# A change to a kernel

A Trainium2 kernel in Tile for eight cores. Each change is traced through the code before it is run; then its result is given, and at the end why.

## The inputs

From the reference program:

~~~python
kernel_name = 'mk_adj_resnorm_d1_adj_r2_d9d0b1'
_drawn_inputs = setup_float32
def setup_float32(seed: int=0):
    np.random.seed(seed)
    _w = jnp.asarray
    def _rec_inputs():
        import jax
        import jax.numpy as jnp
        _gk = jax.random.key(0)
        x = -0.0005207 + 1.001 * jax.random.normal(jax.random.fold_in(_gk, 1), (8192, 128), jnp.float32)
        _a = jax.random.bernoulli(jax.random.fold_in(_gk, 2), 0.000488281, (8192, 8192))
        _a = jnp.logical_or(_a, jnp.swapaxes(_a, -1, -2))
        _a = jnp.logical_or(_a, jnp.eye(8192, dtype=bool))
        _af = _a.astype(jnp.float32)
        adj = _af
        return (x, adj)
    x, adj = _rec_inputs()
    def _L0_gnn_setup():
        import jax, jax.numpy as jnp
        import numpy as np
        NEG_INF = -9000000000000000.0
        NEG_SLOPE = 0.2
        key = jax.random.key(0)
        k1, k2, k3, k4 = jax.random.split(key, 4)
        N, d_in, d_out = (4096, 128, 128)
        x = jax.random.normal(k1, (N, d_in), dtype=jnp.float32)
        adj = jax.random.randint(k2, (N, N), 0, 2).astype(jnp.float32)
        W = jax.random.normal(k3, (d_in, d_out), dtype=jnp.float32) * (1.0 / np.sqrt(d_in))
        a = jax.random.normal(k4, (2 * d_out,), dtype=jnp.float32) * (1.0 / np.sqrt(2 * d_out))
        return {'x': x, 'adj': adj, 'W': W, 'a': a}
    _L0_gnn_all = _L0_gnn_setup()
    _L0_gnn_in = {k: v for k, v in _L0_gnn_all.items() if k in ('W', 'a')}
    del _L0_gnn_all
    return {'x': x, 'adj': adj, 'L0_gnn_W': _L0_gnn_in['W'], 'L0_gnn_a': _L0_gnn_in['a']}
def setup_float32(seed=0):
    import zlib
    import numpy as np
    out = dict(_drawn_inputs(seed))
    spreads = {}
    factors = {}
    for name, (base, spread) in spreads.items():
        noise = np.random.default_rng([zlib.crc32(name.encode()), seed]).standard_normal(out[name].shape)
        drawn = base * np.exp(spread * noise) if base else spread * noise
        out[name] = jnp.asarray(drawn.astype(out[name].dtype))
    for name, factor in factors.items():
        out[name] = (out[name] * factor).astype(out[name].dtype)
    return out
def setup_inputs():
    return {k: jnp.asarray(v).astype(jnp.bfloat16) for k, v in setup_float32(0).items()}
~~~

## The kernel

This version passes the check below.

~~~python
from concourse import bass, mybir
BF = mybir.dt.bfloat16
F32 = mybir.dt.float32
Alu = mybir.AluOpType
Act = mybir.ActivationFunctionType
AX = mybir.AxisListType
N = 8192
D = 128
R = 1024
NT = N // 128
RT = R // 128
G = 32
def input_shard_spec():
    return {"adj": (("core_a", "core_b", "hbm"), None)}
def kernel(tc, ins, outs):
    nc = tc.nc
    x, adj, W, a = ins["x"], ins["adj"], ins["L0_gnn_W"], ins["L0_gnn_a"]
    out = outs[0]
    with (
        tc.sbuf_pool(name="const", bufs=1) as cp,
        tc.sbuf_pool(name="adjp", bufs=3) as ap_,
        tc.sbuf_pool(name="work", bufs=3) as wp,
    ):
        w_sb = cp.tile([128, D], BF, name="w_sb")
        a_sb = cp.tile([128, 2, D], BF, name="a_sb")
        XC = 4
        x_all = []
        for c in range(XC):
            xt = cp.tile([128, G // XC, 2, D], BF, name=f"x_all{c}")
            rows = N // XC
            nc.sync.dma_start(
                out=xt[:],
                in_=x[c * rows:(c + 1) * rows, :].rearrange("(g p e) d -> p g e d", p=128, e=2),
            )
            x_all.append(xt)
        nc.scalar.dma_start(out=w_sb[:], in_=W[:, :])
        nc.scalar.dma_start(out=a_sb[:], in_=a[:].rearrange("(o k d) -> o k d", o=1, k=2).to_broadcast([128, 2, D]))
        pid = nc.gpsimd.partition_id()
        x_own = cp.tile([128, RT, D], BF, name="x_own")
        nc.gpsimd.dma_start(out=x_own[:], in_=x[bass.ds(pid * R, R), :].rearrange("(p t) d -> p t d", t=RT))
        adjd = cp.tile([128, RT], BF, name="adjd")
        flat = adj[:, :].flatten()
        nc.gpsimd.dma_start(
            out=adjd[:],
            in_=flat[bass.ds(pid * R, R, N + 1)].rearrange("(p t) -> p t", t=RT),
        )
        JC = 1024
        CP = JC // 256
        adj_v = adj[:, :].rearrange("(p t) j -> p t j", t=RT)
        adj_t = []
        def load_adj(c):
            at = ap_.tile([128, RT, JC], BF, name="at")
            nc.sync.dma_start(out=at[:], in_=adj_v[:, :, c * JC:(c + 1) * JC])
            adj_t.append(at)
        zero = cp.tile([128, 512], BF, name="zero")
        nc.vector.memset(zero[:], 0.0)
        eps = cp.tile([128, 1], F32, name="eps")
        nc.vector.memset(eps[:], 1e-5)
        ident_f = cp.tile([128, 128], F32, name="ident_f")
        nc.gpsimd.memset(ident_f[:], 1.0)
        nc.gpsimd.affine_select(out=ident_f[:], in_=ident_f[:], pattern=[[-1, 128]], compare_op=Alu.is_equal,
                                fill=0.0, base=0, channel_multiplier=1)
        ident = cp.tile([128, 128], BF, name="ident")
        nc.vector.tensor_copy(ident[:], ident_f[:])
        ones2 = cp.tile([2, 128], F32, name="ones2")
        nc.vector.memset(ones2[:], 1.0)
        every = cp.tile([128, 8, RT, D], BF, name="every")
        nc.gpsimd.memset(every[:], 0.0)
        rec = cp.tile([128, D + 1], F32, name="rec")
        nc.gpsimd.tensor_copy(rec[:, 0:D - 1], ident_f[:, 0:D - 1])
        nc.gpsimd.tensor_scalar(rec[:, D - 1:D], ident_f[:, D - 1:D], 1.0, None, Alu.subtract)
        nc.gpsimd.tensor_copy(rec[:, D:D + 1], ident_f[:, D - 1:D])
        prod = cp.tile([128, 2, D], F32, name="prod")
        wa = cp.tile([128, 2], F32, name="wa")
        for k in range(2):
            nc.vector.tensor_tensor(prod[:, k, :], a_sb[:, k, :], w_sb[:], Alu.mult)
        nc.vector.tensor_reduce(out=wa[:], in_=prod[:], axis=AX.X, op=Alu.add)
        wa4 = cp.tile([128, 4], BF, name="wa4")
        wlo = cp.tile([128, 2], F32, name="wlo")
        nc.vector.tensor_copy(wa4[:, 0:2], wa[:])
        nc.vector.tensor_tensor(wlo[:], wa[:], wa4[:, 0:2], Alu.subtract)
        nc.vector.tensor_copy(wa4[:, 2:4], wlo[:])
        wsb = cp.tile([128, 2, 128], BF, name="wsb")
        for k in range(2):
            nc.vector.tensor_scalar(wsb[:, k, :], zero[:, 0:128], wa4[:, 2 * k:2 * k + 1], None, Alu.add)
        wmean = cp.tile([128, 1], F32, name="wmean")
        nc.vector.tensor_reduce(out=wmean[:], in_=w_sb[:], axis=AX.X, op=Alu.add)
        nc.vector.tensor_scalar(wmean[:], wmean[:], -1.0 / D, None, Alu.mult)
        wc = cp.tile([128, D], BF, name="wc")
        nc.vector.tensor_scalar(wc[:], w_sb[:], wmean[:], None, Alu.add)
        xT = cp.tile([128, NT + RT, 128], BF, name="xT")
        xw = cp.tile([128, NT + RT, D], BF, name="xw")
        nc.gpsimd.memset(xw[:, :, D - 1:D], 1.0)
        tcol = cp.tile([128, NT], F32, name="tcol")
        scol = cp.tile([128, RT, 2], F32, name="scol")
        rb = cp.tile([128, 2, 512], BF, name="rb")
        b_col = cp.tile([128, NT], F32, name="b_col")
        c_col = cp.tile([128, NT], F32, name="c_col")
        mx = cp.tile([128, 2], F32, name="mx")
        tm = cp.tile([128, 4], F32, name="tm")
        dfix = cp.tile([128, RT], F32, name="dfix")
        def xtile(n):
            if n >= NT:
                return x_own[:, n - NT, :]
            g, e = n // 2, n % 2
            return x_all[g // (G // XC)][:, g % (G // XC), e, :]
        with tc.psum_pool(name="ph", bufs=1) as php:
            sc = php.tile([128, NT + RT, 4], F32, name="sc")
            sbc = php.tile([128, 2, 512], F32, name="sbc")
            for k in range(10):
                nc.tensor.matmul(sbc[:, k % 2, :], zero[:, 0:128], zero[:], start=True, stop=True)
            order = list(range(NT)) + list(range(NT, NT + RT))
            NB = (NT + RT) // 8
            def stage_t(blk):
                pt = php.tile([128, 8, 128], BF, name="pt", bufs=2)
                for k in range(8):
                    nc.tensor.transpose(pt[:, k, :], xtile(blk * 8 + k), ident[:])
                if blk % 3 == 2:
                    nc.scalar.copy(xT[:, blk * 8:blk * 8 + 8, :], pt[:])
                else:
                    nc.vector.tensor_copy(xT[:, blk * 8:blk * 8 + 8, :], pt[:])
            def stage_s(blk):
                for k in range(8):
                    n = blk * 8 + k
                    nc.tensor.matmul(sc[:, n, :], xT[:, n, :], wa4[:], start=True, stop=True)
            def stage_w(hb):
                pw = php.tile([128, 4, D], F32, name="pw", bufs=2)
                for k in range(4):
                    nc.tensor.matmul(pw[:, k, :], xT[:, hb * 4 + k, :], wc[:], start=True, stop=True)
                if hb % 3 == 2:
                    nc.vector.tensor_copy(xw[:, hb * 4:hb * 4 + 4, 0:D - 1], pw[:, :, 0:D - 1])
                else:
                    nc.scalar.copy(xw[:, hb * 4:hb * 4 + 4, 0:D - 1], pw[:, :, 0:D - 1])
            for blk in range(NB):
                stage_t(blk)
                if blk == 0:
                    load_adj(0)
                if blk >= 1:
                    stage_s(blk - 1)
                if blk >= 3:
                    stage_w(blk - 3)
            stage_s(NB - 1)
            for h in range(2):
                for k in range(2):
                    nc.tensor.matmul(sbc[:, h, :], wsb[:, k, :], xT[:, NT:NT + RT, h * 64:(h + 1) * 64],
                                     start=k == 0, stop=k == 1)
            sc_sb = cp.tile([128, NT + RT, 4], F32, name="sc_sb")
            nc.vector.tensor_copy(sc_sb[:], sc[:])
            nc.vector.tensor_tensor(tcol[:], sc_sb[:, 0:NT, 1], sc_sb[:, 0:NT, 3], Alu.add)
            nc.vector.tensor_reduce(out=mx[:, 0:1], in_=tcol[:], axis=AX.X, op=Alu.max)
            nc.vector.tensor_reduce(out=mx[:, 1:2], in_=tcol[:], axis=AX.X, op=Alu.min, negate=True)
            mm = php.tile([128, 256], F32, name="mm")
            nc.tensor.transpose(mm[0:2, 0:128], mx[:], ident_f[:])
            m2 = cp.tile([2, 1], F32, name="m2")
            nc.vector.tensor_reduce(out=m2[:], in_=mm[0:2, 0:128], axis=AX.X, op=Alu.max)
            m2d = cp.tile([2, 2], F32, name="m2d")
            nc.vector.tensor_scalar(m2d[:], ident_f[0:2, 0:2], m2[:], None, Alu.mult)
            nc.tensor.matmul(mm[:, 128:130], ones2[:], m2d[:], start=True, stop=True)
            nc.vector.tensor_scalar(tm[:, 2:3], mm[:, 128:129], -0.8, None, Alu.mult)
            nc.vector.tensor_scalar(tm[:, 3:4], mm[:, 128:129], -0.2, None, Alu.mult)
            nc.vector.tensor_copy(tm[:, 0:2], mm[:, 128:130])
            nc.scalar.activation(b_col[:], tcol[:], Act.Exp, bias=tm[:, 2:3], scale=0.8)
            for h in range(2):
                nc.scalar.activation(rb[:, h, :], sbc[:, h, :], Act.Exp, bias=tm[:, 2:3], scale=-0.8)
                nc.vector.tensor_scalar(rb[:, h, :], rb[:, h, :], 1.0, None, Alu.min)
            nc.scalar.activation(c_col[:], tcol[:], Act.Exp, bias=tm[:, 3:4], scale=0.2)
            for hb in range((NB - 3), 2 * NB):
                stage_w(hb)
        nc.vector.tensor_tensor(scol[:], sc_sb[:, NT:NT + RT, 0:2], sc_sb[:, NT:NT + RT, 2:4], Alu.add)
        ro = cp.tile([128, RT], F32, name="ro")
        bo = cp.tile([128, RT], F32, name="bo")
        cown = cp.tile([128, RT], F32, name="cown")
        nc.scalar.activation(ro[:], scol[:, :, 0], Act.Exp, bias=tm[:, 2:3], scale=-0.8)
        nc.scalar.activation(bo[:], scol[:, :, 1], Act.Exp, bias=tm[:, 2:3], scale=0.8)
        nc.scalar.activation(cown[:], scol[:, :, 1], Act.Exp, bias=tm[:, 3:4], scale=0.2)
        nc.vector.tensor_scalar(ro[:], ro[:], 1.0, None, Alu.min)
        nc.vector.tensor_tensor(bo[:], bo[:], ro[:], Alu.max)
        nc.vector.tensor_tensor(bo[:], bo[:], cown[:], Alu.mult)
        nod = cp.tile([128, RT], F32, name="nod")
        nc.vector.tensor_scalar(nod[:], adjd[:], 0.0, None, Alu.is_le)
        nc.vector.tensor_tensor(dfix[:], bo[:], nod[:], Alu.mult)
        y_all = cp.tile([128, RT, D], BF, name="y_all")
        dg = cp.tile([128, RT, 128], BF, name="dg")
        POOL_PAIRS = {g for g in range(2, G - 4) if g % 8 in (2, 5, 7)}
        with tc.psum_pool(name="pm", bufs=1, reuse_waits="tile") as pmp:
            pts, pTs = {}, {}
            def stage_tr(g):
                if g % CP == 0 and g > 0:
                    load_adj(g // CP)
                at = adj_t[g // CP]
                j0 = (g % CP) * 256
                pt = pmp.tile([128, 2, 2, RT, 64], BF, name="pta", bufs=3)
                for e in range(2):
                    for t in range(RT):
                        for h in range(2):
                            q = slice(h * 64, (h + 1) * 64)
                            nc.tensor.transpose(pt[:, h, e, t, :], at[q, t, j0 + e:j0 + 256:2], ident[q, q])
                pts[g] = pt
            def stage_ew(g):
                gt = wp.tile([128, 2, 2, 512], BF, name="gt", bufs=4)
                for e in range(2):
                    n = 2 * g + e
                    nc.vector.tensor_scalar(gt[:, :, e, :], rb[:], b_col[:, n:n + 1], c_col[:, n:n + 1], Alu.max, Alu.mult)
                pT = wp.tile([128, 2, 2, 512], BF, name="pT", bufs=6)
                f = lambda ap: ap.rearrange("p h e r -> p (h e r)")
                pin = pts[g][:].rearrange("p h e t q -> p (h e t q)")
                if g in POOL_PAIRS:
                    av = wp.tile([128, 2048], BF, name="av", bufs=2)
                    nc.scalar.copy(av[:], pin)
                    nc.gpsimd.tensor_tensor(f(pT[:]), av[:], f(gt[:]), Alu.mult)
                else:
                    nc.vector.tensor_tensor(f(pT[:]), pin, f(gt[:]), Alu.mult)
                pTs[g] = pT
            zT = pmp.tile([128, 2, 512], F32, name="zT")
            done = []
            def stage_mm(g):
                for e in range(2):
                    for h in range(2):
                        nc.tensor.matmul(zT[:, h, :], xw[:, 2 * g + e, :], pTs[g][:, h, e, :],
                                         start=(not done and e == 0), stop=(len(done) == G - 1 and e == 1))
                done.append(g)
                if len(done) == 6:
                    for t in range(RT):
                        nc.scalar.activation(dg[:, t, :], ident[:], Act.Copy, scale=dfix[:, t:t + 1])
                        for h in range(2):
                            nc.tensor.matmul(zT[:, h, t * 64:(t + 1) * 64], xw[:, NT + t, :],
                                             dg[:, t, h * 64:(h + 1) * 64],
                                             start=False, stop=False, skip_group_check=True)
            sched = []
            for b in range(G // 2 + 3):
                for g in (2 * b, 2 * b + 1):
                    if g < G:
                        stage_tr(g)
                        stage_ew(g)
                for g in range(G):
                    lag = 3 if g in POOL_PAIRS else 1
                    if g // 2 + lag == b:
                        stage_mm(g)
            zs = cp.tile([128, RT, 2, 64], F32, name="zs")
            zv = zT[:].rearrange("p h (t q) -> p h t q", q=64)
            nc.scalar.copy(zs[:, :, 0, :], zv[:, 0])
            nc.vector.tensor_copy(zs[:, :, 1, :], zv[:, 1])
            v = cp.tile([128, RT, D], F32, name="v")
            st = cp.tile([128, RT, 6], F32, name="st")
            ag = cp.tile([128, RT, 2], F32, name="ag")
            rs = cp.tile([128, RT], F32, name="rs")
            rstd = cp.tile([128, RT], F32, name="rstd")
            PC = 2
            for c in range(RT // PC):
                ts_ = slice(c * PC, (c + 1) * PC)
                for t in range(c * PC, (c + 1) * PC):
                    ph = pmp.tile([128, D + 1], F32, name="pta", bufs=3)
                    nc.tensor.matmul(ph[:], zs[:, t, :, :].rearrange("p h q -> p (h q)"), rec[:], start=True, stop=True)
                    nc.vector.reciprocal(rs[:, t:t + 1], ph[:, D:D + 1])
                    nc.vector.scalar_tensor_tensor(v[:, t, :], ph[:, 0:D], rs[:, t:t + 1], x_own[:, t, :], Alu.mult, Alu.add)
                    nc.vector.bn_stats(st[:, t, :], v[:, t, :])
                    nc.vector.bn_aggr(ag[:, t, :], st[:, t, :])
                nc.scalar.activation(rstd[:, ts_], ag[:, ts_, 1], Act.Sqrt, bias=eps[:])
                nc.vector.reciprocal(rstd[:, ts_], rstd[:, ts_])
                for t in range(c * PC, (c + 1) * PC):
                    nc.vector.tensor_scalar(y_all[:, t, :], v[:, t, :], ag[:, t, 0:1], rstd[:, t:t + 1], Alu.subtract, Alu.mult)
        NP = RT // PC
        out_v = out[:, :].rearrange("(r p t) d -> p r t d", r=8, p=128)
        with tc.collective(replica_groups=[list(range(8))], shared_outs=[every[:]], sems=NP) as cc:
            for c in range(NP):
                ts_ = slice(c * PC, (c + 1) * PC)
                inc = cc.remote_dma_broadcast_einops(
                    every[:, :, ts_, :].rearrange("p r t d -> p r (t d)"), y_all[:, ts_, :].rearrange("p t d -> p (t d)"),
                    remote_sem=cc.sems[c], repeat="R p f -> S p R f")
                cc.wait_inc(cc.sems[c], inc, acquire=[every[:, :, ts_, :]])
                nc.sync.dma_start(out=out_v[:, :, ts_, :], in_=every[:, :, ts_, :])
~~~

## The check

Each version is built for the chip and then run in the instruction-level simulator with its race detector on. The run must end, and the outputs must be finite and agree with the reference within bounds. A version can fail by a data race, a semaphore race, a deadlock, NaN or inf, wrong values, a read of memory that it has not written, or a refusal by the build. The simulator fills memory that was never written with NaN and refuses most reads of bytes that still belong to an earlier tile. Tile gives a tile its slot at its first write; tiles of one tag take their slots in the order in which the code first writes them, while other ready work may be reordered; a deadlock over slots is found when the kernel is built.

## Change 1, to the kernel above

~~~diff
--- before.py
+++ after.py
@@ -11,39 +11,22 @@
 RT = R // 128
 G = 32
 def input_shard_spec():
-    return {"adj": (("core_a", "core_b", "hbm"), None)}
+    return {"adj": (("core_a", "core_b", "hbm"), None), "x": (("core_a", "core_b", "hbm"), None)}
 def kernel(tc, ins, outs):
     nc = tc.nc
     x, adj, W, a = ins["x"], ins["adj"], ins["L0_gnn_W"], ins["L0_gnn_a"]
     out = outs[0]
     with (
         tc.sbuf_pool(name="const", bufs=1) as cp,
-        tc.sbuf_pool(name="adjp", bufs=3) as ap_,
+        tc.sbuf_pool(name="adjp", bufs=5) as ap_,
         tc.sbuf_pool(name="work", bufs=3) as wp,
     ):
+        x_own = cp.tile([128, RT, D], BF, name="x_own")
         w_sb = cp.tile([128, D], BF, name="w_sb")
         a_sb = cp.tile([128, 2, D], BF, name="a_sb")
-        XC = 4
-        x_all = []
-        for c in range(XC):
-            xt = cp.tile([128, G // XC, 2, D], BF, name=f"x_all{c}")
-            rows = N // XC
-            nc.sync.dma_start(
-                out=xt[:],
-                in_=x[c * rows:(c + 1) * rows, :].rearrange("(g p e) d -> p g e d", p=128, e=2),
-            )
-            x_all.append(xt)
+        nc.sync.dma_start(out=x_own[:], in_=x[:, :].rearrange("(p t) d -> p t d", t=RT))
         nc.scalar.dma_start(out=w_sb[:], in_=W[:, :])
         nc.scalar.dma_start(out=a_sb[:], in_=a[:].rearrange("(o k d) -> o k d", o=1, k=2).to_broadcast([128, 2, D]))
-        pid = nc.gpsimd.partition_id()
-        x_own = cp.tile([128, RT, D], BF, name="x_own")
-        nc.gpsimd.dma_start(out=x_own[:], in_=x[bass.ds(pid * R, R), :].rearrange("(p t) d -> p t d", t=RT))
-        adjd = cp.tile([128, RT], BF, name="adjd")
-        flat = adj[:, :].flatten()
-        nc.gpsimd.dma_start(
-            out=adjd[:],
-            in_=flat[bass.ds(pid * R, R, N + 1)].rearrange("(p t) -> p t", t=RT),
-        )
         JC = 1024
         CP = JC // 256
         adj_v = adj[:, :].rearrange("(p t) j -> p t j", t=RT)
@@ -52,20 +35,21 @@
             at = ap_.tile([128, RT, JC], BF, name="at")
             nc.sync.dma_start(out=at[:], in_=adj_v[:, :, c * JC:(c + 1) * JC])
             adj_t.append(at)
+        ident = cp.tile([128, 128], BF, name="ident")
+        nc.gpsimd.memset(ident[:], 1.0)
+        nc.gpsimd.affine_select(out=ident[:], in_=ident[:], pattern=[[-1, 128]], compare_op=Alu.is_equal,
+                                fill=0.0, base=0, channel_multiplier=1)
         zero = cp.tile([128, 512], BF, name="zero")
         nc.vector.memset(zero[:], 0.0)
+        xw_own = cp.tile([128, RT, D], BF, name="xw_own")
+        nc.vector.memset(xw_own[:, :, D - 1:D], 1.0)
+        ones1 = cp.tile([1, 128], F32, name="ones1")
+        nc.vector.memset(ones1[:], 1.0)
         eps = cp.tile([128, 1], F32, name="eps")
         nc.vector.memset(eps[:], 1e-5)
         ident_f = cp.tile([128, 128], F32, name="ident_f")
-        nc.gpsimd.memset(ident_f[:], 1.0)
-        nc.gpsimd.affine_select(out=ident_f[:], in_=ident_f[:], pattern=[[-1, 128]], compare_op=Alu.is_equal,
-                                fill=0.0, base=0, channel_multiplier=1)
-        ident = cp.tile([128, 128], BF, name="ident")
-        nc.vector.tensor_copy(ident[:], ident_f[:])
-        ones2 = cp.tile([2, 128], F32, name="ones2")
-        nc.vector.memset(ones2[:], 1.0)
+        nc.vector.tensor_copy(ident_f[:], ident[:])
         every = cp.tile([128, 8, RT, D], BF, name="every")
-        nc.gpsimd.memset(every[:], 0.0)
         rec = cp.tile([128, D + 1], F32, name="rec")
         nc.gpsimd.tensor_copy(rec[:, 0:D - 1], ident_f[:, 0:D - 1])
         nc.gpsimd.tensor_scalar(rec[:, D - 1:D], ident_f[:, D - 1:D], 1.0, None, Alu.subtract)
@@ -81,112 +65,113 @@
         nc.vector.tensor_tensor(wlo[:], wa[:], wa4[:, 0:2], Alu.subtract)
         nc.vector.tensor_copy(wa4[:, 2:4], wlo[:])
         wsb = cp.tile([128, 2, 128], BF, name="wsb")
-        for k in range(2):
-            nc.vector.tensor_scalar(wsb[:, k, :], zero[:, 0:128], wa4[:, 2 * k:2 * k + 1], None, Alu.add)
         wmean = cp.tile([128, 1], F32, name="wmean")
-        nc.vector.tensor_reduce(out=wmean[:], in_=w_sb[:], axis=AX.X, op=Alu.add)
-        nc.vector.tensor_scalar(wmean[:], wmean[:], -1.0 / D, None, Alu.mult)
         wc = cp.tile([128, D], BF, name="wc")
-        nc.vector.tensor_scalar(wc[:], w_sb[:], wmean[:], None, Alu.add)
-        xT = cp.tile([128, NT + RT, 128], BF, name="xT")
-        xw = cp.tile([128, NT + RT, D], BF, name="xw")
-        nc.gpsimd.memset(xw[:, :, D - 1:D], 1.0)
-        tcol = cp.tile([128, NT], F32, name="tcol")
-        scol = cp.tile([128, RT, 2], F32, name="scol")
+        xT = cp.tile([128, 2, 64, RT], BF, name="xT")
+        xTn = xT[:].rearrange("d h q t -> d (h q t)").rearrange("d (n m) -> d n m", n=RT)
+        xw = cp.tile([128, 8, RT, D], BF, name="xw")
+        t_own = cp.tile([128, RT], F32, name="t_own")
+        tcol = cp.tile([128, 8, RT], F32, name="tcol")
+        s_own = cp.tile([128, RT], F32, name="s_own")
+        ts0 = cp.tile([128, RT, 4], F32, name="ts0")
         rb = cp.tile([128, 2, 512], BF, name="rb")
         b_col = cp.tile([128, NT], F32, name="b_col")
         c_col = cp.tile([128, NT], F32, name="c_col")
-        mx = cp.tile([128, 2], F32, name="mx")
         tm = cp.tile([128, 4], F32, name="tm")
         dfix = cp.tile([128, RT], F32, name="dfix")
-        def xtile(n):
-            if n >= NT:
-                return x_own[:, n - NT, :]
-            g, e = n // 2, n % 2
-            return x_all[g // (G // XC)][:, g % (G // XC), e, :]
+        y_all = cp.tile([128, RT, D], BF, name="y_all")
+        LIM = 30.0
+        LOGK = -40.0
+        RMAX = 2.0 ** 35
         with tc.psum_pool(name="ph", bufs=1) as php:
-            sc = php.tile([128, NT + RT, 4], F32, name="sc")
+            sc = php.tile([128, RT, 4], F32, name="sc")
             sbc = php.tile([128, 2, 512], F32, name="sbc")
             for k in range(10):
                 nc.tensor.matmul(sbc[:, k % 2, :], zero[:, 0:128], zero[:], start=True, stop=True)
-            order = list(range(NT)) + list(range(NT, NT + RT))
-            NB = (NT + RT) // 8
-            def stage_t(blk):
-                pt = php.tile([128, 8, 128], BF, name="pt", bufs=2)
-                for k in range(8):
-                    nc.tensor.transpose(pt[:, k, :], xtile(blk * 8 + k), ident[:])
-                if blk % 3 == 2:
-                    nc.scalar.copy(xT[:, blk * 8:blk * 8 + 8, :], pt[:])
-                else:
-                    nc.vector.tensor_copy(xT[:, blk * 8:blk * 8 + 8, :], pt[:])
-            def stage_s(blk):
-                for k in range(8):
-                    n = blk * 8 + k
-                    nc.tensor.matmul(sc[:, n, :], xT[:, n, :], wa4[:], start=True, stop=True)
-            def stage_w(hb):
+            pt = php.tile([128, 2, 4, 128], BF, name="pt")
+            for h in range(2):
+                for k in range(4):
+                    nc.tensor.transpose(pt[:, h, k, :], x_own[:, h * 4 + k, :], ident[:])
+            xTo = xT[:].rearrange("d h q t -> d t (h q)")
+            nc.vector.tensor_copy(xTo[:, 0:4, :], pt[:, 0])
+            nc.scalar.copy(xTo[:, 4:8, :], pt[:, 1])
+            for n in range(RT):
+                nc.tensor.matmul(sc[:, n, :], xTn[:, n], wa4[:], start=True, stop=True)
+            nc.vector.tensor_copy(ts0[:], sc[:])
+            nc.vector.tensor_tensor(t_own[:], ts0[:, :, 1], ts0[:, :, 3], Alu.add)
+            nc.vector.tensor_reduce(out=wmean[:], in_=w_sb[:], axis=AX.X, op=Alu.add)
+            nc.vector.tensor_scalar(wmean[:], wmean[:], -1.0 / D, None, Alu.mult)
+            nc.vector.tensor_scalar(wc[:], w_sb[:], wmean[:], None, Alu.add)
+            for h in range(2):
                 pw = php.tile([128, 4, D], F32, name="pw", bufs=2)
                 for k in range(4):
-                    nc.tensor.matmul(pw[:, k, :], xT[:, hb * 4 + k, :], wc[:], start=True, stop=True)
-                if hb % 3 == 2:
-                    nc.vector.tensor_copy(xw[:, hb * 4:hb * 4 + 4, 0:D - 1], pw[:, :, 0:D - 1])
+                    nc.tensor.matmul(pw[:, k, :], xTn[:, h * 4 + k], wc[:], start=True, stop=True)
+                if h:
+                    nc.vector.tensor_copy(xw_own[:, h * 4:h * 4 + 4, 0:D - 1], pw[:, :, 0:D - 1])
                 else:
-                    nc.scalar.copy(xw[:, hb * 4:hb * 4 + 4, 0:D - 1], pw[:, :, 0:D - 1])
-            for blk in range(NB):
-                stage_t(blk)
-                if blk == 0:
-                    load_adj(0)
-                if blk >= 1:
-                    stage_s(blk - 1)
-                if blk >= 3:
-                    stage_w(blk - 3)
-            stage_s(NB - 1)
+                    nc.scalar.copy(xw_own[:, h * 4:h * 4 + 4, 0:D - 1], pw[:, :, 0:D - 1])
+            with tc.collective(replica_groups=[list(range(8))], shared_outs=[tcol[:], xw[:]], sems=2) as cc:
+                inc = cc.remote_dma_broadcast_einops(
+                    tcol[:], t_own[:], remote_sem=cc.sems[0], repeat="R p f -> S p R f")
+                inc2 = cc.remote_dma_broadcast_einops(
+                    xw[:].rearrange("p r n d -> p r (n d)"), xw_own[:].rearrange("p n d -> p (n d)"),
+                    remote_sem=cc.sems[1], repeat="R p f -> S p R f")
+                cc.wait_inc(cc.sems[0], inc, acquire=[tcol[:]])
+                cc.wait_inc(cc.sems[1], inc2, acquire=[xw[:]])
+            mx = cp.tile([128, 1], F32, name="mx")
+            nc.vector.tensor_reduce(out=mx[:], in_=t_own[:], axis=AX.X, op=Alu.max)
+            mm = php.tile([128, 256], F32, name="mm")
+            nc.tensor.transpose(mm[0:1, 0:128], mx[:], ident_f[:])
+            m1 = cp.tile([1, 1], F32, name="m1")
+            nc.vector.tensor_reduce(out=m1[:], in_=mm[0:1, 0:128], axis=AX.X, op=Alu.max)
+            nc.tensor.matmul(mm[:, 128:129], ones1[:], m1[:], start=True, stop=True)
+            nc.vector.tensor_scalar(tm[:, 0:1], mm[:, 128:129], -0.8, None, Alu.mult)
+            nc.vector.tensor_scalar(tm[:, 1:2], mm[:, 128:129], -0.2, LOGK, Alu.mult, Alu.add)
+            for k in range(2):
+                nc.vector.tensor_scalar(wsb[:, k, :], zero[:, 0:128], wa4[:, 2 * k:2 * k + 1], None, Alu.add)
             for h in range(2):
                 for k in range(2):
-                    nc.tensor.matmul(sbc[:, h, :], wsb[:, k, :], xT[:, NT:NT + RT, h * 64:(h + 1) * 64],
+                    nc.tensor.matmul(sbc[:, h, :], wsb[:, k, :], xT[:, h].rearrange("d q t -> d t q"),
                                      start=k == 0, stop=k == 1)
-            sc_sb = cp.tile([128, NT + RT, 4], F32, name="sc_sb")
-            nc.vector.tensor_copy(sc_sb[:], sc[:])
-            nc.vector.tensor_tensor(tcol[:], sc_sb[:, 0:NT, 1], sc_sb[:, 0:NT, 3], Alu.add)
-            nc.vector.tensor_reduce(out=mx[:, 0:1], in_=tcol[:], axis=AX.X, op=Alu.max)
-            nc.vector.tensor_reduce(out=mx[:, 1:2], in_=tcol[:], axis=AX.X, op=Alu.min, negate=True)
-            mm = php.tile([128, 256], F32, name="mm")
-            nc.tensor.transpose(mm[0:2, 0:128], mx[:], ident_f[:])
-            m2 = cp.tile([2, 1], F32, name="m2")
-            nc.vector.tensor_reduce(out=m2[:], in_=mm[0:2, 0:128], axis=AX.X, op=Alu.max)
-            m2d = cp.tile([2, 2], F32, name="m2d")
-            nc.vector.tensor_scalar(m2d[:], ident_f[0:2, 0:2], m2[:], None, Alu.mult)
-            nc.tensor.matmul(mm[:, 128:130], ones2[:], m2d[:], start=True, stop=True)
-            nc.vector.tensor_scalar(tm[:, 2:3], mm[:, 128:129], -0.8, None, Alu.mult)
-            nc.vector.tensor_scalar(tm[:, 3:4], mm[:, 128:129], -0.2, None, Alu.mult)
-            nc.vector.tensor_copy(tm[:, 0:2], mm[:, 128:130])
-            nc.scalar.activation(b_col[:], tcol[:], Act.Exp, bias=tm[:, 2:3], scale=0.8)
-            for h in range(2):
-                nc.scalar.activation(rb[:, h, :], sbc[:, h, :], Act.Exp, bias=tm[:, 2:3], scale=-0.8)
-                nc.vector.tensor_scalar(rb[:, h, :], rb[:, h, :], 1.0, None, Alu.min)
-            nc.scalar.activation(c_col[:], tcol[:], Act.Exp, bias=tm[:, 3:4], scale=0.2)
-            for hb in range((NB - 3), 2 * NB):
-                stage_w(hb)
-        nc.vector.tensor_tensor(scol[:], sc_sb[:, NT:NT + RT, 0:2], sc_sb[:, NT:NT + RT, 2:4], Alu.add)
-        ro = cp.tile([128, RT], F32, name="ro")
-        bo = cp.tile([128, RT], F32, name="bo")
-        cown = cp.tile([128, RT], F32, name="cown")
-        nc.scalar.activation(ro[:], scol[:, :, 0], Act.Exp, bias=tm[:, 2:3], scale=-0.8)
-        nc.scalar.activation(bo[:], scol[:, :, 1], Act.Exp, bias=tm[:, 2:3], scale=0.8)
-        nc.scalar.activation(cown[:], scol[:, :, 1], Act.Exp, bias=tm[:, 3:4], scale=0.2)
-        nc.vector.tensor_scalar(ro[:], ro[:], 1.0, None, Alu.min)
-        nc.vector.tensor_tensor(bo[:], bo[:], ro[:], Alu.max)
-        nc.vector.tensor_tensor(bo[:], bo[:], cown[:], Alu.mult)
-        nod = cp.tile([128, RT], F32, name="nod")
-        nc.vector.tensor_scalar(nod[:], adjd[:], 0.0, None, Alu.is_le)
-        nc.vector.tensor_tensor(dfix[:], bo[:], nod[:], Alu.mult)
-        y_all = cp.tile([128, RT, D], BF, name="y_all")
+            for h in range(2):
+                nc.scalar.activation(rb[:, h, :], sbc[:, h, :], Act.Exp, bias=tm[:, 0:1], scale=-0.8)
+                nc.vector.tensor_scalar(rb[:, h, :], rb[:, h, :], RMAX, None, Alu.min)
+            tcf = tcol[:].rearrange("p r n -> p (r n)")
+            nc.scalar.activation(b_col[:], tcf, Act.Exp, bias=tm[:, 0:1], scale=0.8)
+            nc.scalar.activation(c_col[:], tcf, Act.Exp, bias=tm[:, 1:2], scale=0.2)
+        def diagonal():
+            pid = nc.gpsimd.partition_id()
+            adjd = cp.tile([128, RT], BF, name="adjd")
+            flat = adj[:, :].flatten()
+            nc.gpsimd.dma_start(
+                out=adjd[:],
+                in_=flat[bass.ds(pid * R, R, N + 1)].rearrange("(n p) -> p n", n=RT),
+            )
+            ro = cp.tile([128, RT], F32, name="ro")
+            bo = cp.tile([128, RT], F32, name="bo")
+            cown = cp.tile([128, RT], F32, name="cown")
+            nod = cp.tile([128, RT], F32, name="nod")
+            nc.vector.tensor_tensor(s_own[:], ts0[:, :, 0], ts0[:, :, 2], Alu.add)
+            nc.scalar.activation(ro[:], s_own[:], Act.Exp, bias=tm[:, 0:1], scale=-0.8)
+            nc.vector.tensor_scalar(ro[:], ro[:], RMAX, None, Alu.min)
+            nc.scalar.activation(bo[:], t_own[:], Act.Exp, bias=tm[:, 0:1], scale=0.8)
+            nc.scalar.activation(cown[:], t_own[:], Act.Exp, bias=tm[:, 1:2], scale=0.2)
+            nc.vector.tensor_tensor(bo[:], bo[:], ro[:], Alu.max)
+            nc.vector.tensor_tensor(bo[:], bo[:], cown[:], Alu.mult)
+            nc.vector.tensor_scalar(nod[:], adjd[:], 0.0, None, Alu.is_le)
+            nc.vector.tensor_tensor(dfix[:], bo[:], nod[:], Alu.mult)
         dg = cp.tile([128, RT, 128], BF, name="dg")
         POOL_PAIRS = {g for g in range(2, G - 4) if g % 8 in (2, 5, 7)}
         with tc.psum_pool(name="pm", bufs=1, reuse_waits="tile") as pmp:
             pts, pTs = {}, {}
             def stage_tr(g):
-                if g % CP == 0 and g > 0:
-                    load_adj(g // CP)
+                if g == 0:
+                    for c in range(5):
+                        load_adj(c)
+                elif g % CP == 0 and len(adj_t) < N // JC:
+                    load_adj(len(adj_t))
+                if g == 6:
+                    diagonal()
                 at = adj_t[g // CP]
                 j0 = (g % CP) * 256
                 pt = pmp.tile([128, 2, 2, RT, 64], BF, name="pta", bufs=3)
@@ -194,7 +179,7 @@
                     for t in range(RT):
                         for h in range(2):
                             q = slice(h * 64, (h + 1) * 64)
-                            nc.tensor.transpose(pt[:, h, e, t, :], at[q, t, j0 + e:j0 + 256:2], ident[q, q])
+                            nc.tensor.transpose(pt[:, h, e, t, :], at[q, t, j0 + e * 128:j0 + e * 128 + 128], ident[q, q])
                 pts[g] = pt
             def stage_ew(g):
                 gt = wp.tile([128, 2, 2, 512], BF, name="gt", bufs=4)
@@ -207,25 +192,26 @@
                 if g in POOL_PAIRS:
                     av = wp.tile([128, 2048], BF, name="av", bufs=2)
                     nc.scalar.copy(av[:], pin)
-                    nc.gpsimd.tensor_tensor(f(pT[:]), av[:], f(gt[:]), Alu.mult)
+                    nc.gpsimd.tensor_tensor(f(pT[:]), av[:], f(gt[:]), Alu.min)
                 else:
-                    nc.vector.tensor_tensor(f(pT[:]), pin, f(gt[:]), Alu.mult)
+                    nc.vector.tensor_tensor(f(pT[:]), pin, f(gt[:]), Alu.min)
                 pTs[g] = pT
             zT = pmp.tile([128, 2, 512], F32, name="zT")
             done = []
             def stage_mm(g):
                 for e in range(2):
                     for h in range(2):
-                        nc.tensor.matmul(zT[:, h, :], xw[:, 2 * g + e, :], pTs[g][:, h, e, :],
+                        nc.tensor.matmul(zT[:, h, :], xw[:, g // 4, 2 * (g % 4) + e, :], pTs[g][:, h, e, :],
                                          start=(not done and e == 0), stop=(len(done) == G - 1 and e == 1))
                 done.append(g)
-                if len(done) == 6:
+                if len(done) == 12:
                     for t in range(RT):
                         nc.scalar.activation(dg[:, t, :], ident[:], Act.Copy, scale=dfix[:, t:t + 1])
-                        for h in range(2):
-                            nc.tensor.matmul(zT[:, h, t * 64:(t + 1) * 64], xw[:, NT + t, :],
-                                             dg[:, t, h * 64:(h + 1) * 64],
-                                             start=False, stop=False, skip_group_check=True)
+                        h, q0 = t // 4, t % 4 * 16
+                        nc.tensor.matmul(
+                            zT[:, h, :].rearrange("d (t q) -> d t q", q=64)[:, :, q0:q0 + 16], xw_own[:, t, :],
+                            dg[:, t, :].rearrange("k (q t) -> k t q", t=RT),
+                            start=False, stop=False, skip_group_check=True)
             sched = []
             for b in range(G // 2 + 3):
                 for g in (2 * b, 2 * b + 1):
~~~

### Trace

1. Hunks in order.
   - The shard spec gains `x`, so `x` becomes [1024, 128] per core. `adjp` goes from 3 to 5 bufs. `x_all` is dropped, and `x_own` is loaded from the whole local `x`.
   - `ident` is built in bf16 and cast to `ident_f`. `xw_own` and `ones1` are new. The memset of `every` goes.
   - `xT` becomes [128, 2, 64, 8]. `xw`, [128, 8, 8, 128], and `tcol`, [128, 8, 8], are filled by a first collective with two semaphores.
   - The max becomes local to the core, `LOGK` and `RMAX` appear, and `diagonal()` is moved to g = 6.
   - Five adjacency chunks are preloaded. Column order becomes contiguous, `mult` becomes `min`, and the diagonal matmuls get a strided output at 12 done.

2. Do node orders agree? `x[:, :].rearrange("(p t) d -> p t d", t=RT)` puts row 8p+t at partition p. The transpose of `x_own[:, t, :]` gives [d, p], stored through `xT[:].rearrange("d h q t -> d t (h q)")`. The h stride is 512 = 64·8, so (h q) merges legally. The flat position is h·512+q·8+t, which is the local row.
   - `xTn[:, n]` is therefore rows 128n to 128n+127 on all trips. `sc[:, n, :]`, `t_own[:, n]` and `xw_own[:, n, :]` all hold row 128n+p.

3. Do the gathered tiles match the adjacency columns? `tcol[p, r, n]` is node 1024r+128n+p, so `b_col` column 8r+n is a global 128-node tile.
   - `at[q, t, j0 + e * 128:j0 + e * 128 + 128]` with chunk g//4 and j0 = (g%4)·256 gives columns 256g+128e, which is tile 2g+e.
   - `xw[:, g // 4, 2 * (g % 4) + e, :]` is tile 8(g//4)+2(g%4)+e = 2g+e. At g=0 this is tiles 0 and 1, at g=13 tiles 26 and 27 (r=3, n=2 and 3), and at g=31 tiles 62 and 63 (r=7, n=6 and 7). They agree.

4. Destination columns: `pt[:, h, e, t, :]` puts column t·64+q in half h. `rb` comes from `xT[:, h].rearrange("d q t -> d t q")`, also t·64+q. The moving operand keeps its partitions in dim 0 with two free steps, 512 columns in all, so it is one bank per h.

5. Is a core-local maximum M legitimate? For row i the weight over exp(s+M) is exp(0.2(t−M))·max(exp(0.8(t−M)), exp(−0.8(s+M))). M is constant over a core's rows and cancels in the row's normalisation.
   - With a local M, b can exceed 1, so the old cap of 1 on `rb` would alter weights. `RMAX` is 2^35, which equals exp(24.3). The cap is harmless when b stays below it, meaning t−M < 30. Normal inputs with scores of a few units, and M taken over 1024 nodes, stay far below this.

6. Can `min` replace `mult`? `c_col` carries exp(−40), about 4e-18. Even `RMAX` times that is about 1.5e-7, times exp(0.2(t−M)), so gt stays below 1.
   - For adj = 1 the minimum is gt, and for adj = 0 it is 0 because gt is not negative. Both are exact.
   - Values near 1e-18 are normal in bf16. Row sums are near 1e-17 and their reciprocals near 1e17, inside fp32. The same factor enters `xw` sums and the ones column, then divides out at `rs`.
   - The self edge exists by `jnp.eye`, so no denominator is zero.

7. Missing ones column? `nc.vector.memset(xw_own[:, :, D - 1:D], 1.0)` writes it, and the two `pw` copies fill 0:D−1 for tiles 0–3 and 4–7. All 1024 elements of `xw_own` are written before the broadcast. `rec` is built from `ident_f`, now written by the cast.

8. The first collective: `t_own` goes to `tcol` on `cc.sems[0]`, `xw_own` to `xw` on `cc.sems[1]`. One semaphore belongs to each transfer, so one broadcast's early completions cannot meet the other's wait, the mixing that the Trainium skill's DMA page warns of.
   - `acquire=[tcol[:]]` and `acquire=[xw[:]]` precede the reads by `tcf` and `stage_mm`. The r index covers eight ranks and the free lengths are 8 and 1024, so each wait covers a full tile.
   - Nothing reads or writes `tcol` or `xw` before that, and both live in bufs=1 `const`, so no earlier tenant exists.

9. Does dropping the `every` memset leave unwritten bytes? The four final chunks cover t = 0–1, 2–3, 4–5 and 6–7 over all r, and each output DMA reads only its acquired slice. How `shared_outs` places a tile with no local write is builder code that is not printed. `tcol` and `xw` depend on the same declaration. The printed lines show no read before acquisition.

10. PSUM in `ph`: sc 1, sbc 2, pt 1 (2·4·128·2 = 2048 B), pw 2, mm 1, for 7 banks. VectorE and ScalarE both read the single `pt` bank, halves 0 and 1. The two engines reading one bank would collide on the chip, but Tile serializes a same-bank pair within a tensor. `pm` keeps 3·2+2 = 8 banks.

11. Max path: `mx` [128,1] is transposed to `mm[0:1, 0:128]` and reduced to `m1` [1,1]. Then `ones1` [1,128] by `m1` gives [128,1]. The bias columns `tm[:, 0:1]` and `tm[:, 1:2]` are written, and no one reads columns 2 and 3.

12. Adjacency slots: at g=0 chunks 0–4 fill five slots. At g=4 chunk 5 takes chunk 0's slot, whose readers g=0–3 are already traced. At g=8 and g=12 come chunks 6 and 7. At g=16 `len(adj_t)` is 8, so loading stops. No reader of a released slot stands behind its refill, so no cycle forms.
   - SBUF: 5·16 = 80 KiB, work 16+24+8 = 48 KiB, const about 60 KiB (`every` and `xw` 16 each). Near 188 KiB, well under 208.

13. Diagonal: `"(n p) -> p n"` fits row 128n+p. The last element on core 7 is 7168+1023·8193 = 8388607, the final one of the shard. `dfix` is traced at g=6 (b=3).
   - Matmuls run g=0,1 at b=1, 3 at b=2, 4 at b=3, and 2 and 6 at b=4, so 12 done comes well after. All columns of both banks have been written, so start=False accumulates.
   - Tile t has local p = 16t+q, hence h = t//4 and q0 = (t%4)·16. Output [t,q] and moving "k t q" agree. `dfix` is zero anyway for this adjacency.

14. Operands: GpSimd `min` takes `av` and `gt`, both in SBUF. VectorE `min` has one PSUM input. Reductions write F32. `affine_select` on bf16 holds only 0 and 1.

15. Weighing: no index, order or range fault was found. The riskiest access is the matmul reading `xw` filled by peers, closed by `cc.wait_inc(cc.sems[1], inc2, acquire=[xw[:]])`. The residue is the unwritten `shared_outs` tiles. The forecast is that the version should pass.

Verdict before the run: it passes the check (chance of passing: 80 in 100).

### Result

The version was refused by the build.

~~~text
AssertionError: tensor_tensor on nc.gpsimd: min with in0 dt.bfloat16, in1 dt.bfloat16 and out dt.bfloat16 has no Pool-engine datapath: with a floating-point out the Pool engine runs only pow, or add, subtract and mult on floating-point inputs (neuron-cc: NCC_IBIR766 "the Pool engine only supports pow/add/subtract/mult for float TensorTensor", or NCC_IXCG966 / NCC_IXCG083 when in0 is a 32- or 64-bit integer); use nc.vector.tensor_tensor
~~~

## Trying a fix

The message names `tensor_tensor on nc.gpsimd` with `min`, both inputs and the output `dt.bfloat16`: for a floating-point output the Pool engine runs only pow, add, subtract and mult. The one matching line is `nc.gpsimd.tensor_tensor(f(pT[:]), av[:], f(gt[:]), Alu.min)`, first reached at g = 2, the first pair in `POOL_PAIRS`. The change set this off by replacing `Alu.mult` there. Step 14 looked only at where the operands lie. A repair that keeps the line on Pool needs an operation that the Pool engine has and that gives the same product. The adjacency holds only 0 and 1 and `gt` is finite, so `mult` gives 0 or `gt` exactly, as `min` does for `gt` between 0 and 1. This keeps the work split of `POOL_PAIRS`; the VectorE line may keep `min`. The other printed Pool arithmetic, for `rec`, uses subtract.

~~~diff
--- before.py
+++ after.py
@@ -193,5 +193,5 @@
                     av = wp.tile([128, 2048], BF, name="av", bufs=2)
                     nc.scalar.copy(av[:], pin)
-                    nc.gpsimd.tensor_tensor(f(pT[:]), av[:], f(gt[:]), Alu.min)
+                    nc.gpsimd.tensor_tensor(f(pT[:]), av[:], f(gt[:]), Alu.mult)
                 else:
                     nc.vector.tensor_tensor(f(pT[:]), pin, f(gt[:]), Alu.min)
~~~

The refused operation is gone, and `mult` on these operands built in the version before the change. Both branches still give equal weights, including the factor from `LOGK`, so the row normalisation cancels it. Buffers and order stay as they were. The remaining risk is a fault that the refusal hid: the first collective into `tcol` and `xw`, the missing memset of `every`, or the strided diagonal output. The indices of the last agree, so a pass is likely. Chance of passing: 82 in 100.

The patched version passed the check.

The run confirms that `mult` in the Pool branch ends the refusal and that the rest of change 1 meets the check; the patched version was not run on a chip. The patch cures the fault for the check. It gives up `min` for the pairs in `POOL_PAIRS`, while the VectorE branch keeps it. Issuing `Alu.min` on `nc.vector` there would be another place to mend, at the price of the Pool share.

## Why change 1 failed

The deciding rule stands in the message and comes from neuron-cc: an ALU operation has to be one that the issuing engine runs for the dtypes at hand, so VectorE and Pool can differ on the same tensors. Before the change both branches of `stage_ew` used `Alu.mult`, an operation on Pool's list, and that protected the Pool line.

On a chip. The build refuses this version, so no program exists and nothing reaches a chip.

The trace in hindsight. Step 14 went wrong. It said "GpSimd `min` takes `av` and `gt`, both in SBUF" and closed on memory placement alone. That Pool has a `min` for bf16 tensors was assumed, not checked. The diff printed the evidence to look at: the `nc.gpsimd.tensor_tensor` line changed its last argument from `Alu.mult` to `Alu.min`, a new ALU operation for that engine.

Step 6 asked whether `min` gives the right values, which it does for this adjacency, and did not ask on which engine each of the two lines runs. Step 15 then named the matmul's read of the gathered `xw` as the riskiest access, and the refused line was not weighed. The patched version leaves that collective as it was and passes.

To carry over. When a change swaps the ALU operation of an instruction issued on `nc.gpsimd`, check that operation for that engine and dtype separately from its VectorE twin: by the message, a tensor_tensor there with a floating-point output is limited to pow, or add, subtract and mult on floating-point inputs.
